# A change to a kernel

A Trainium2 kernel in raw Bass. Each change is traced through the code before it is run; then its result is given, and at the end why.

## The inputs

The reference program's inputs, by name, type and shape:

~~~text
L0_attn_a_x: float32 [2, 1024, 128]
L0_attn_a_W_qk: float32 [128, 2048]
L0_attn_a_W_out: float32 [1024, 128]
L0_attn_b_W_in: float32 [128, 512]
L0_attn_b_b_in: float32 [512]
L0_attn_b_conv_w: float32 [256, 3]
L0_attn_b_conv_b: float32 [256]
L0_attn_b_W_dt: float32 [256, 64]
L0_attn_b_b_dt: float32 [64]
L0_attn_b_W_B: float32 [256, 64]
L0_attn_b_b_B: float32 [64]
L0_attn_b_W_C: float32 [256, 64]
L0_attn_b_b_C: float32 [64]
L0_attn_b_W_si: float32 [64, 256]
L0_attn_b_b_si: float32 [256]
L0_attn_b_D: float32 [256]
L0_attn_b_W_out: float32 [256, 128]
L0_attn_b_b_out: float32 [128]
L0_ffn_gate_w: float32 [128, 16]
L0_ffn_gate_b: float32 [16]
L0_ffn_shared_wg: float32 [128, 64]
L0_ffn_shared_wu: float32 [128, 64]
L0_ffn_shared_wd: float32 [64, 128]
L0_ffn_experts_wg: float32 [16, 128, 64]
L0_ffn_experts_wu: float32 [16, 128, 64]
L0_ffn_experts_wd: float32 [16, 64, 128]
~~~

## The kernel

This version passes the check below. Parts that the changes do not touch are left out, as marked.

~~~python
from contextlib import ExitStack
import concourse.bass as bass
from concourse import mybir
FP32 = mybir.dt.float32
F32R = mybir.dt.float32r
BF16 = mybir.dt.bfloat16
I32 = mybir.dt.int32
ALU = mybir.AluOpType
ACT = mybir.ActivationFunctionType
AX = mybir.AxisListType
P = 128
BATCH, SEQ, D = 2, 1024, 128
TOKENS = BATCH * SEQ
TILES = TOKENS // P
BANK = 512
GROUPS = TOKENS // BANK
PER = BANK // P
EPS = 1e-5
HEADS, DH = 16, 64
# ... lines 20 to 22 left out
MASKED = -3.0e38
# ... lines 24 to 26 left out
def wait(eng, sem, value):
    if not isinstance(value, int) or value > 0:
        eng.wait_ge(sem, value)
def bcast(ap, n):
    return ap.unsqueeze(2).to_broadcast([ap.shape[0], ap.shape[1], n])
class Scope:
    def __init__(self, nc, tag):
        self.nc, self.tag, self.stack = nc, tag, ExitStack()
# ... lines 35 to 39 left out
    def sb(self, name, shape, dt=FP32):
        return self.stack.enter_context(self.nc.sbuf_tensor(f"{self.tag}_{name}", shape, dt))
    def ps(self, name, n=1):
        banks = [self.stack.enter_context(self.nc.psum_tensor(f"{self.tag}_{name}{i}", [P, BANK], FP32))
                 for i in range(n)]
        return banks if n > 1 else banks[0]
    def sem(self, name):
        return self.stack.enter_context(self.nc.semaphore(f"{self.tag}_{name}"))
def row_statistics(dve, stats, moments, x, small, count, done):
    for t in range(x.shape[1]):
        last = dve.bn_stats(stats[:, t, :], x[:, t, :])
    last.then_inc(small, 1)
    dve.wait_ge(small, count + 1)
    for t in range(x.shape[1]):
        last = dve.bn_aggr(moments[:, t, :], stats[:, t, :])
    last.then_inc(done, 1)
    return count + 1
def scale_rows(dve, out, x, moments, rstd, done):
# ... lines 58 to 140 stand in the diff
         [(3, 4, 8)], [(4, 4, 8)], [(5, 5, 8), (7, 7, 8)]]
NSLOT = len(SLOTS)
MAX_FILLS = [[(0, 0, 1, 0), (1, 0, 2, P)], [(3, 0, 4, 0)], [(2, 0, 3, 0)], [(4, 0, 4, 0)], [(5, 0, 4, 0)],
             [(6, 4, 7, 0)], [(6, 0, 4, 0)], [(7, 0, 4, 0)], [(4, 4, 5, 0), (5, 4, 6, P)], [(7, 4, 8, 0)]]
NMAX = len(MAX_FILLS)
BURSTS = [[(0, 0), (1, 0), (2, 0), (1, 1)], [(3, 0), (2, 1)], [(4, 0)], [(5, 0), (6, 0)], [(7, 0), (8, 0), (8, 1)]]
NBURST = len(BURSTS)
ROUNDS = [[("M", 0), ("S", 0), ("M", 1)], [("mask", 1), ("M", 2), ("S", 1), ("S", 2), ("M", 3)],
          [("M", 4), ("S", 3), ("S", 4), ("M", 5)], [("M", 6), ("S", 5), ("S", 6), ("M", 7)],
          [("mask", 7), ("M", 8), ("S", 7), ("S", 8), ("M", 9)]]
DIAGONAL = [slot for slot in range(NSLOT) if any(a == j for j, a, _ in SLOTS[slot])]
FIRST_OF_HALF = {0: 0, 1: 1}
BURST_OF = [max(r for r, b in enumerate(BURSTS) if any(s == slot for s, _ in b)) for slot in range(NSLOT)]
SUM_NEEDS = [1, 0, 1, 2, 4, 2, 5, 6, 7, 8, 8]
# ... lines 155 to 163 stand in the diff
            if r == 0 and more:
                uses.append(("T", unit + 1, 0))
            uses += [(what, unit if what == "S" else unit + 1, n) for what, n in row if what == "S" or what == "M" and more]
# ... lines 167 to 173 stand in the diff
        def two(name, dt=F32R):
            return [s.sb(f"{name}{u}", [P, SEQ], dt) for u in range(2)]
        qh, ql, kh, kl, m_rows = two("qh"), two("ql"), two("kh"), two("kl"), two("m_rows")
        probs = s.sb("probs", [P, 2, NSLOT * BANK])
        sums = k.x[:, :, :].rearrange("p t d -> p (t d)").rearrange("p (l q) -> p l q", l=2)
        k_nat = [s.sb(f"k_nat{u}", [P, QT, P]) for u in range(3)]
        k_t = k.room[:, 0:SEQ]
# ... lines 181 to 192 left out
        ring = [s.stack.enter_context(nc.psum_tensor(f"at_ring{i}", [P, 2, BANK], FP32)) for i in range(3)]
        out_ps, misc = s.ps("out"), s.ps("misc")
        consts, cleared = s.sem("consts"), s.sem("cleared")
        w_loaded, w_split = s.sem("w_loaded"), s.sem("w_split")
        proj_ready, hi_done, kt_done = s.sem("proj_ready"), s.sem("hi_done"), s.sem("kt_done")
        k_low, q_low = s.sem("k_low"), s.sem("q_low")
        knat_ps_ready, knat_done = s.sem("knat_ps_ready"), s.sem("knat_done")
        max_ready, max_taken, row_max_done = s.sem("max_ready"), s.sem("max_taken"), s.sem("row_max_done")
        rows_ps_ready, rows_done = s.sem("rows_ps_ready"), s.sem("rows_done")
        scores_ready, exp_done, av_done, summed = s.sem("scores_ready"), s.sem("exp_done"), s.sem("av_done"), s.sem("summed_up")
        den_ready, ln_done, inv_done, out_used = s.sem("den_ready"), s.sem("ln_done"), s.sem("inv_done"), s.sem("out_used")
        inv_spread = [s.sem(f"inv_spread{h}") for h in range(2)]
# ... lines 205 to 211 left out
        def pair(what, unit, n=0):
            return ring[number[(what, unit, n)] % 3]
        def pair_free(pe, what, unit, n=0):
# ... lines 215 to 220 left out
            if before == "M":
                pe.wait_ge(max_taken, NMAX * u + m + 1)
# ... lines 223 to 233 left out
        def keys_low(eng, unit):
            eng.wait_ge(hi_done, 2 * unit + 1)
            eng.tensor_tensor(kl[unit % 2][:, :], k_t, kh[unit % 2][:, :].bitcast(FP32), ALU.subtract).then_inc(k_low, 1)
        def load_w(sp, p):
            wait(sp, w_split, 2 * p)
            sp.dma_start(w_raw[:, :, :], wq_view[:, :, p * P:(p + 1) * P]).then_inc(w_loaded, 16)
        def split_w(pool, p):
            pool.wait_ge(w_loaded, 16 * (p + 1))
            wait(pool, proj_ready, 4 * (p - 1))
            pool.tensor_copy(w_hi[p % 2][:, :, :], w_raw[:, :, :]).then_inc(w_split, 1)
            pool.wait_ge(w_split, 2 * p + 1)
# ... lines 245 to 251 stand in the diff
            pool.memset(after_query[:, :], 0.0).then_inc(consts, 1)
            pool.wait_ge(consts, 4)
            pool.affine_select(out=after_query[:, BANK - P:BANK], in_=after_query[:, BANK - P:BANK], compare_op=ALU.is_ge,
                               fill=MASKED, base=0, pattern=[[-1, P]], channel_multiplier=1).then_inc(consts, 1)
            pool.wait_ge(consts, 5)
            for l in range(2):
                pool.affine_select(out=eye2[rows(l), :, :], in_=eye2[rows(l), :, :], compare_op=ALU.not_equal, fill=1.0,
                                   base=0, pattern=[[DH, 2], [-1, P]], channel_multiplier=1).then_inc(consts, 1)
                pool.affine_select(out=mask2[rows(l), :, :], in_=mask2[rows(l), :, :], compare_op=ALU.is_ge, fill=MASKED,
# ... lines 261 to 275 stand in the diff
                def spread(g, half):
                    n, w = 2 * g + half, BANK // 2
                    sp.wait_ge(inv_done, n + 1)
                    wait(sp, out_used, n - 1)
                    for l in range(2):
                        for c in range(2):
# ... lines 282 to 287 stand in the diff
                        load_w(sp, unit // 2 + 2)
                    if unit:
                        spread(unit - 1, 1)
                    if unit < UNITS - 1:
                        spread(unit, 0)
                sp.wait_ge(knat_ps_ready, UNITS)
                sp.wait_ge(k_low, UNITS)
                load_w_out(sp)
            @block.gpsimd
            def _(pool):
                def add_up(unit, n):
# ... lines 299 to 324 left out
                    elif n == 8:
                        done = more(4, 8, 7, 0)
                    elif n == 9:
                        done = more(5, 8, 8, 0)
# ... lines 329 to 339 stand in the diff
            def _(act):
                def keys_high(unit):
                    act.wait_ge(proj_ready, 2 * unit + 1)
                    if unit:
                        act.wait_ge(knat_ps_ready, unit)
                        act.wait_ge(k_low, unit)
                    bank = pair("K", unit)[:, :, :].rearrange("p h c -> p (h c)")
                    act.activation(k_t, bank, ACT.Copy).then_inc(kt_done, 1)
                    act.activation(kh[unit % 2][:, :], bank, ACT.Copy).then_inc(hi_done, 1)
                def queries_high(unit):
                    act.wait_ge(proj_ready, 2 * unit + 2)
                    bank = pair("Q", unit)[:, :, :].rearrange("p h c -> p (h c)")
                    act.activation(qh[unit % 2][:, :], bank, ACT.Copy).then_inc(hi_done, 1)
# ... lines 353 to 358 left out
                def invert(g, half):
                    n = 2 * g + half
                    act.wait_ge(den_ready, dens(g, half + 1))
                    wait(act, inv_spread[half], SPREADS * 16 * g)
                    if g < UNITS - 1:
                        to, den = inv_q[half][:, :], misc[:, 0:BANK // 2]
                    else:
                        to, den = inv[half][:, :], misc[:, :]
                        wait(act, out_used, n - 1)
                    act.activation(to, den, ACT.Ln).then_inc(ln_done, 1)
                    act.wait_ge(ln_done, n + 1)
                    act.activation(to, to, ACT.Exp, scale=-1.0).then_inc(inv_done, 1)
                def exponentials(unit, slot):
                    act.wait_ge(scores_ready, 2 * (NSLOT * unit + slot) + 2)
                    if unit:
                        act.wait_ge(av_done, 2 * (NBURST * (unit - 1) + BURST_OF[slot]) + 2)
# ... lines 375 to 385 stand in the diff
                    more = unit + 1 < UNITS
                    for r, row in enumerate(ROUNDS):
                        if r == 0 and more:
                            natural_keys(unit + 1)
                        if r == 1 and unit:
                            invert(unit - 1, 1)
                        if r == 3:
                            invert(unit, 0)
# ... lines 394 to 401 left out
            def _(dve):
                def queries_low(unit):
                    dve.wait_ge(hi_done, 2 * unit + 2)
                    bank = pair("Q", unit)[:, :, :].rearrange("p h c -> p (h c)")
                    dve.tensor_tensor(ql[unit % 2][:, :], bank, qh[unit % 2][:, :].bitcast(FP32), ALU.subtract)\
                       .then_inc(q_low, 1)
                def maxima(unit, m):
                    dve.wait_ge(max_ready, 2 * (NMAX * unit + m) + 2)
# ... lines 410 to 421 left out
                def join_maxima(unit):
                    dve.wait_ge(max_taken, NMAX * (unit + 1))
                    wait(dve, rows_ps_ready, 2 * unit)
                    dve.reduce_max(row_max[:, :, 0:QT], half_max[:, :, :, :], AX.X).then_inc(row_max_done, 1)
                def max_rows(unit):
                    dve.wait_ge(rows_ps_ready, 2 * unit + 2)
                    dve.tensor_tensor(m_rows[unit % 2][:, :].rearrange("r (i q) -> r i q", i=QT),
                                      misc[:, 0:P].unsqueeze(1).to_broadcast([P, QT, P]), bcast(neg_pick[:, :], P), ALU.mult)\
                       .then_inc(rows_done, 1)
                def scale_out(g, half):
                    if g < UNITS - 1:
                        dve.wait_ge(inv_spread[half], SPREADS * 16 * (g + 1))
                    else:
                        dve.wait_ge(inv_done, 2 * g + half + 1)
                    dve.wait_ge(av_done, 2 * (NBURST * g + (NBURST if half else 1)))
# ... lines 437 to 457 stand in the diff
                            if what == "M" and more:
                                maxima(unit + 1, m)
                        if r == 0 and unit and more:
                            keys_low(dve, unit + 1)
                        if r == NBURST - 1:
# ... lines 463 to 468 left out
                            if unit + 2 < UNITS:
                                queries_low(unit + 2)
                for half in range(2):
                    scale_out(UNITS - 1, half)
            @block.tensor
            def _(pe):
                def project(unit, what):
                    p, a = unit // 2, int(what == "K")
# ... lines 477 to 482 stand in the diff
                        pe.matmul(out, w_hi[p % 2][:, a, :], k.xlo[:, c], start=False, stop=False)
                        last = pe.matmul(out, w_lo[p % 2][:, a, :], k.xhi[:, c], start=False, stop=True)
                    last.then_inc(proj_ready, 1)
                def turn_keys(unit):
                    pe.wait_ge(kt_done, unit + 1)
                    pair_free(pe, "T", unit)
                    for j in range(QT):
                        for l in range(2):
                            last = pe.transpose(pair("T", unit)[:, l, j * DH:(j + 1) * DH], k_t[rows(l), j * P:(j + 1) * P],
                                                k.ident[rows(l), rows(l)])
                    last.then_inc(knat_ps_ready, 1)
# ... lines 494 to 519 left out
                def scores(unit, slot):
# ... lines 521 to 526 left out
                    for seg, (j, a, b) in enumerate(SLOTS[slot]):
                        q, keys, o = slice(a * P, b * P), slice(j * P, (j + 1) * P), at_slot(slot, seg) - slot * BANK
                        to = [out[:, l, o:o + (b - a) * P] for l in range(2)]
# ... lines 530 to 543 left out
                def outputs(g, r):
# ... lines 545 to 549 left out
                    pe.wait_ge(exp_done, NSLOT * g + max(slot for slot, _ in BURSTS[r]) + 1)
# ... lines 551 to 560 left out
                def denominators(g, half):
                    pe.wait_ge(summed, NSUM * g + HALF_SUMS[half])
                    if half:
                        pe.wait_ge(rows_done, min(g + 2, UNITS))
                    wait(pe, ln_done, 2 * g + half)
                    for l in range(2):
                        if g == UNITS - 1:
                            pe.matmul(misc[rows(l), :], ones[:, :], sums[:, l, half * BANK:(half + 1) * BANK],
                                      start=True, stop=True).then_inc(den_ready, 1)
                            continue
                        for c in range(2):
# ... lines 572 to 589 stand in the diff
                        if r == 0 and unit < UNITS:
                            turn_max(unit)
                        if unit:
                            outputs(unit - 1, r)
# ... lines 594 to 599 left out
                        if r == 0 and more:
                            turn_keys(unit + 1)
# ... lines 602 to 613 left out
RING = 2
# ... lines 615 to 618 left out
PREPARE = dict(statistics=-21, root=-17, norm=-14, residual=-13, turn=-12, high=-12,
               low=-12, logits=-10, sigmoid=-9, natural=-8, route1=-8, route2=-8, route3=-7, turn_w=-5, w_high=-5)
# ... lines 621 to 630 left out
        for piece in pieces:
# ... lines 632 to 644 left out
class GroupNorm:
    def __init__(self, s, tag):
        self.xn = s.sb(f"{tag}_xn", [P, PER, D])
        self.stats, self.moments = s.sb(f"{tag}_stats", [P, PER, 6]), s.sb(f"{tag}_moments", [P, PER, 2])
        self.sd, self.rstd = [s.sb(f"{tag}_{n}", [P, PER]) for n in ("sd", "rstd")]
        self.small, self.varied, self.rooted, self.normed, self.turned, self.high, self.low = [
            s.sem(f"{tag}_{n}") for n in ("small", "varied", "rooted", "normed", "turned", "high", "low")]
    def statistics(self, dve, n, x):
        row_statistics(dve, self.stats, self.moments, x, self.small, 2 * n, self.varied)
    def norm(self, dve, n, x):
        dve.wait_ge(self.rooted, n + 1)
        dve.reciprocal(self.rstd[:, :], self.sd[:, :]).then_inc(self.small, 1)
        dve.wait_ge(self.small, 2 * n + 2)
        wait(dve, self.turned, n)
        scale_rows(dve, self.xn, x, self.moments, self.rstd, self.normed)
    def low_part(self, dve, n, lo, hi, bank):
        dve.wait_ge(self.high, n + 1)
        dve.tensor_tensor(lo, bank[:, :], hi.bitcast(FP32), ALU.subtract).then_inc(self.low, 1)
    def root(self, act, n, eps):
        act.wait_ge(self.varied, n + 1)
        act.activation(self.sd[:, :], self.moments[:, :, 1], ACT.Sqrt, bias=eps[:, :]).then_inc(self.rooted, 1)
    def high_part(self, act, n, hi, bank):
        act.wait_ge(self.turned, n + 1)
        act.activation(hi, bank[:, :], ACT.Copy).then_inc(self.high, 1)
    def turn(self, pe, n, bank, ident):
        pe.wait_ge(self.normed, n + 1)
        for t in range(PER):
            last = pe.transpose(bank[:, t * P:(t + 1) * P], self.xn[:, t, :], ident[:, :])
        last.then_inc(self.turned, 1)
def mixture(nc, tag, k, f, source, source_ready=None, load_x=None, weights=None, next_norm=False, store=None, ahead_of=None, first=None):
    with Scope(nc, tag) as s:
        g_ps, u_ps, acc, misc = s.ps("g", RING), s.ps("u", RING), s.ps("acc"), s.ps("misc", 2)
# ... lines 677 to 681 left out
        wb_loaded = [s.sem(f"wb_loaded{r}") for r in range(SPREAD)]
        g_ready, u_ready = s.sem("g_ready"), s.sem("u_ready")
        gated, weighted = s.sem("gated"), s.sem("weighted")
        hid_ready, down_done, acc_used, stored = s.sem("hid_ready"), s.sem("down_done"), s.sem("acc_used"), s.sem("stored")
        x_loaded = [s.sem(f"x_loaded{n}") for n in range(GROUPS if load_x else 0)]
        sourced, added, summed = s.sem("sourced"), s.sem("added"), s.sem("summed")
        before, after = first or GroupNorm(s, "before"), GroupNorm(s, "after") if next_norm else None
# ... lines 689 to 696 left out
        logit_ready, scored, nat_ready, nat_read = [s.sem(n) for n in ("logit_ready", "scored", "nat_ready", "nat_read")]
        route_step, w_ready, wt_ready, wt_done, wt_stored = [
            s.sem(n) for n in ("route_step", "w_ready", "wt_ready", "wt_done", "wt_stored")]
        wt_far = nc.dram_tensor(f"{tag}_wt_far", [2, EXPERTS, BANK], FP32)
        if weights:
# ... lines 702 to 704 left out
            loaded, split, padded, low_split, iota_made = [
                s.sem(n) for n in ("loaded", "split", "padded", "low_split", "iota_made")]
        def grp(t, n):
            return t[:, n * PER:(n + 1) * PER, :]
        def cols(n):
            return slice(n * BANK, (n + 1) * BANK)
# ... lines 711 to 723 left out
        with nc.Block() as block:
            @block.tensor
            def _(pe):
# ... lines 727 to 807 left out
            def _(act):
# ... lines 809 to 814 left out
                def emit(piece, n, kind):
                    norm = before if kind == "prepare" else after
# ... lines 817 to 843 left out
            def _(dve):
                count = [0]
# ... lines 846 to 862 left out
                def emit(piece, n, kind):
                    norm = before if kind == "prepare" else after
# ... lines 865 to 929 left out
            def _(pool):
# ... lines 931 to 956 left out
            if True:
                @block.sync
                def _(sp):
# ... lines 960 to 995 left out
class StateSpaceWeights:
    def __init__(self, s, ins):
        KT = INNER // P
        self.ins, self.loaded, self.w_in_loaded = ins, s.sem("ssm_loaded"), s.sem("ssm_w_in_loaded")
        self.scaled, self.split = s.sem("ssm_scaled"), s.sem("ssm_split")
        self.w_main, self.tap_row = s.sb("w_main", [P, INNER]), s.sb("tap_row", [P, INNER, TAPS])
        self.b_row, self.edge = s.sb("b_row", [2, INNER]), s.sb("edge", [2, INNER])
        wide = [P, TAPS + 1, INNER]
        self.w_raw, self.w_hi, self.w_lo = s.sb("w_raw", wide), s.sb("w_hi", wide, F32R), s.sb("w_lo", wide, F32R)
        self.b_in = s.sb("b_in", [P, 2 * KT])
        self.conv_w, self.conv_b, self.skip = s.sb("conv_w", [P, KT, TAPS]), s.sb("conv_b", [P, KT]), s.sb("skip", [P, KT])
        self.bias = s.sb("bias", [P, KT])
        self.w_s = {n: s.sb(f"w_{n}", [P, KT, STATE]) for n in ("dt", "B", "C")}
        self.b_s = {n: s.sb(f"b_{n}", [P, 1]) for n in ("dt", "B", "C")}
        self.w_si, self.b_si = s.sb("w_si", [P, INNER]), s.sb("b_si", [P, KT])
        self.w_out, self.b_out = s.sb("w_out", [P, KT, D]), s.sb("b_out", [P, D])
        self.count = 0
    def load(self, sp):
# ... lines 1014 to 1019 left out
        ins = self.ins
# ... lines 1021 to 1054 left out
SSM_BANKS = 4
WARM = 13
def state_space(nc, k, v, z, source, first):
    KT = INNER // P
    LATE = GROUPS - 1
    with Scope(nc, "ss") as s:
        ring, st_ps, turn_ps = s.ps("ring", SSM_BANKS), s.ps("st", 3), s.ps("turn")
        w_s, b_s, w_si, b_si, b_out = v.w_s, v.b_s, v.w_si, v.b_si, v.b_out
        used = [0]
        def room(n):
# ... lines 1065 to 1073 left out
        stats, moments = s.sb("stats", [P, 2, rows, 6]), s.sb("moments", [P, 2, rows, 2])
        sd, rstd = [s.sb(n, [P, 2, rows]) for n in ("sd", "rstd")]
# ... lines 1076 to 1081 left out
        varied, rooted, normed, yt_ready, yt_done = [
            s.sem(n) for n in ("varied", "rooted", "normed", "yt_ready", "yt_done")]
# ... lines 1084 to 1086 left out
        def bank(what, i):
# ... lines 1088 to 1106 left out
        def half(h):
# ... lines 1108 to 1111 left out
        with nc.Block() as block:
            @block.gpsimd
            def _(pool):
                pool.wait_ge(v.loaded, v.count)
                pool.wait_ge(late.normed, 1)
                each = b_out[:, :].unsqueeze(1).to_broadcast([P, TILES, D])
                pool.tensor_tensor(k.x[:, :, :], k.x[:, :, :], each, ALU.add).then_inc(biased, 1)
                for i in range(2 * SETS):
                    h, b, c = tile(i)
                    pool.wait_ge(xs_done, i + 1)
                    pool.tensor_scalar(z[c][:, tokens(b, h)], xs[c][:, tokens(b, h)], v.skip[:, c:c + 1],
                                       b_si[:, c:c + 1], ALU.mult, ALU.add).then_inc(skipped, 1)
                for i, n in ((1, 2), (3, 4), (SETS, SETS + 1), (SETS + 2, SETS + 2)):
                    h, b, c = out_tile(i)
                    pool.wait_ge(closed, n)
                    pool.wait_ge(gate_done, SETS * (h + 1))
                    pool.tensor_tensor(z[c][:, tokens(b, h)], z[c][:, tokens(b, h)], sg[c][:, tokens(b, h)], ALU.mult)
            @block.tensor
            def _(pe):
# ... lines 1131 to 1231 left out
            def _(act):
                def use_main(i):
                    _, _, c = tile(i)
# ... lines 1235 to 1240 left out
                def use_gate(i):
                    h, b, c = tile(i)
                    act.wait_ge(gate_ready, i + 1)
                    act.activation(sg[c][:, tokens(b, h)], bank("gate", i)[:, :], ACT.Sigmoid,
                                   bias=v.b_in[:, KT + c:KT + c + 1]).then_inc(gate_done, 1)
# ... lines 1246 to 1249 left out
                def root(h):
                    act.preload_act_table_set("sqrt_and_others")
                    act.wait_ge(varied, h + 1)
                    act.activation(sd[:, h, :], moments[:, h, :, 1], ACT.Sqrt, bias=k.eps[:, :]).then_inc(rooted, 1)
                    act.preload_act_table_set("sigmoid_and_others")
                def copy(h):
                    act.wait_ge(yt_ready, h + 1)
                    act.activation(yt[:, half(h)], turn_ps[:, :], ACT.Copy).then_inc(yt_done, 1)
# ... lines 1258 to 1260 left out
                act.wait_ge(v.loaded, v.count)
# ... lines 1262 to 1286 left out
            def _(dve):
                count = [0]
                def then(ins):
                    count[0] += 1
                    ins.then_inc(link, 1)
                    dve.wait_ge(link, count[0])
                def edges():
                    taps = v.tap_row[0:2, :, :]
                    dve.scalar_tensor_tensor(out=v.edge[:, :], in0=taps[:, :, 1], scalar=k.ident[0:2, 0:1],
                                             in1=taps[:, :, 0], op0=ALU.mult, op1=ALU.add).then_inc(edged, 1)
                    dve.wait_ge(edged, 1)
                    dve.scalar_tensor_tensor(out=v.edge[:, :], in0=v.edge[:, :], scalar=-1.0, in1=v.b_row[:, :],
                                             op0=ALU.mult, op1=ALU.mult).then_inc(edged, 1)
                def biases():
                    w = v.conv_w
                    dve.tensor_tensor(v.bias[:, :], w[:, :, 0], w[:, :, 1], ALU.add).then_inc(summed_up, 1)
                    dve.wait_ge(summed_up, 1)
                    dve.tensor_tensor(v.bias[:, :], v.bias[:, :], w[:, :, 2], ALU.add).then_inc(summed_up, 1)
                    dve.wait_ge(summed_up, 2)
                    dve.tensor_tensor(v.bias[:, :], v.bias[:, :], v.b_in[:, 0:KT], ALU.mult).then_inc(summed_up, 1)
                    dve.wait_ge(summed_up, 3)
                    dve.tensor_tensor(v.bias[:, :], v.bias[:, :], v.conv_b[:, :], ALU.add).then_inc(summed_up, 1)
                    dve.wait_ge(summed_up, 4)
                def silu(i):
                    h, b, c = tile(i)
                    dve.wait_ge(main_sig, i + 1)
                    dve.scalar_tensor_tensor(out=xs[c][:, tokens(b, h)], in0=bank("main", i)[:, :], scalar=v.bias[:, c:c + 1],
                                             in1=sig[i % 2], op0=ALU.add, op1=ALU.mult).then_inc(xs_done, 1)
                def scan(h):
# ... lines 1316 to 1324 left out
                    dve.scalar_tensor_tensor(out=y[:, r], in0=st_ps[2][:, :], scalar=b_s["C"][:, :],
                                             in1=state[:, r], op0=ALU.add, op1=ALU.mult).then_inc(y_done, 1)
                natural = turn_ps[:, :].rearrange("p (t s) -> p t s", s=STATE)
                def statistics(h):
                    dve.wait_ge(nat_ready, h + 1)
                    count[0] = row_statistics(dve, stats[:, h, :, :], moments[:, h, :, :], natural, link, count[0], varied)
                def norm(h):
                    dve.wait_ge(varied, h + 1)
                    then(dve.tensor_tensor(y_c[:, h, :, :], natural, bcast(moments[:, h, :, 0], STATE), ALU.subtract))
                    dve.wait_ge(rooted, h + 1)
                    then(dve.reciprocal(rstd[:, h, :], sd[:, h, :]))
                    dve.tensor_tensor(y_c[:, h, :, :], y_c[:, h, :, :], bcast(rstd[:, h, :], STATE), ALU.mult)\
                       .then_inc(normed, 1)
# ... lines 1338 to 1351 left out
                dve.wait_ge(v.loaded, v.count)
# ... lines 1353 to 1384 left out
                for i in (SETS + 1, SETS + 3):
                    multiply(i, 2 * SETS, bank("out", i)[:, :], 2 * SETS)
class Box:
    pass
def hybrid_block_kernel(nc, ins, out):
    x_view = ins["attn_a_x"].rearrange("b (t p) d -> p (b t) d", p=P)
    out_view = out.rearrange("b (t p) d -> p (b t) d", p=P)
    def pick(prefix):
        return {n[len(prefix):]: a for n, a in ins.items() if n.startswith(prefix)}
    with Scope(nc, "all") as s:
        k = Box()
        k.x = s.sb("x", [P, TILES, D])
        k.xhi = s.sb("xhi", [P, TOKENS], F32R)
# ... lines 1398 to 1416 stand in the diff
            w_out_loaded = a1.sem("w_out_loaded")
# ... lines 1418 to 1424 stand in the diff
    KT = INNER // P
    k.xr = r.sb("xr", [P, TILES, D])
    f = Box()
    shape = [P, EXPERTS + 2, INTER]
    f.wg_hi, f.wg_lo = r.sb("wg_hi", shape, F32R), r.sb("wg_lo", shape, F32R)
    f.wu_hi, f.wu_lo = r.sb("wu_hi", shape, F32R), r.sb("wu_lo", shape, F32R)
    f.wd = r.sb("wd", [P, STEPS, D])
# ... lines 1432 to 1434 left out
    f.iota = r.sb("iota", [P, PER, EXPERTS])
    ssm = StateSpaceWeights(r, pick("attn_b_"))
    with Scope(nc, "m1w"):
# ... lines 1438 to 1443 left out
        mixture(nc, "m1", k, f, attention_out, source_ready=lambda pe: pe.wait_ge(w_out_loaded, 16), load_x=load_x,
# ... lines 1445 to 1455 left out
def kernel(**inputs):
# ... lines 1457 to 1460 left out
    arrays, ins = {}, {}
    for name, a in inputs.items():
        a = np.ascontiguousarray(a)
        arrays[f"in_{name}"] = a
        ins[name[len("L0_"):]] = nc.dram_tensor(f"in_{name}", a.shape, mybir.dt.from_np(a.dtype),
# ... lines 1466 to 1470 left out
~~~

## The check

Each version is built for the chip and then run in the instruction-level simulator with its race detector on. The run must end, and the outputs must be finite and agree with the reference within bounds. A version can fail by a data race, a semaphore race, a deadlock, NaN or inf, wrong values, a read of memory that it has not written, or a refusal by the build. The simulator fills memory that was never written with NaN and refuses most reads of bytes that still belong to an earlier tile. The race detector takes semaphore waits and drains, with what follows from them, as order. Queue order serves between TensorE's matmuls and transposes, except in the row-tile case below; on another engine it does not order a compute instruction's write after an earlier compute instruction's read, whatever the distance. It also counts as data races, when nothing orders them, two engines on one PSUM bank and 32-partition quadrant, reads included; two matmuls from different row tiles of one tiling mode into one bank and quadrant; and two Pool instructions in which different Q7 cores both read or both write the same 16 partitions, the cores being counted from each operand's start partition. A wait on an engine's compute instruction covers its earlier compute instructions. Most reads of SBUF or PSUM bytes last written under another tensor's name are refused, padding included.

## Change 1, to the kernel above

~~~diff
--- before.py
+++ after.py
@@ -58,83 +58,55 @@
     for t in range(x.shape[1]):
         last = dve.tensor_scalar(out[:, t, :], x[:, t, :], moments[:, t, 0:1], rstd[:, t:t + 1], ALU.subtract, ALU.mult)
     last.then_inc(done, 1)
-def layernorm_transposed(nc, s, k, load, banks, xn, sync_first, vector_first, gpsimd_work):
+class InputNorm:
     EARLY = GROUPS // BATCH
-    tp = banks
-    stats = s.sb("stats", [P, TILES, 6])
-    moments = s.sb("moments", [P, TILES, 2])
-    sd = s.sb("sd", [P, TILES])
-    rstd = s.sb("rstd", [P, TILES])
-    x_loaded = [s.sem(f"x_loaded{n}") for n in range(GROUPS)]
-    small, varied, rooted, normed = s.sem("small"), s.sem("varied"), s.sem("rooted"), s.sem("normed")
-    inverted = s.sem("inverted")
-    transposed, high, low = s.sem("transposed"), s.sem("high"), s.sem("low")
-    def grp(t, n):
+    def __init__(self, s, k, turned, xn, bank):
+        self.k, self.tp, self.xn, self.bank = k, turned, xn, bank
+        self.stats, self.moments = s.sb("stats", [P, TILES, 6]), s.sb("moments", [P, TILES, 2])
+        self.sd, self.rstd = s.sb("sd", [P, TILES]), s.sb("rstd", [P, TILES])
+        self.loaded = [s.sem(f"x_loaded{n}") for n in range(GROUPS)]
+        self.small, self.varied, self.rooted, self.inverted, self.normed, self.transposed, self.high, self.low = [
+            s.sem(n) for n in ("small", "varied", "rooted", "inverted", "normed", "transposed", "high", "low")]
+    def grp(self, t, n):
         return t[:, n * PER:(n + 1) * PER, :]
-    def cols(t, n):
+    def cols(self, t, n):
         return t[:, n * PER:(n + 1) * PER]
-    def norm(eng, n):
-        eng.wait_ge(inverted, n + 1)
-        scale_rows(eng, grp(xn, n), grp(k.x, n), grp(moments, n), cols(rstd, n), normed)
-    def turn(pe, n):
-        pe.wait_ge(normed, n + 1)
+    def load(self, sp, n, x_view):
+        sp.dma_start(self.grp(self.k.x, n), self.grp(x_view, n)).then_inc(self.loaded[n], 16)
+    def statistics(self, dve, n):
+        dve.wait_ge(self.loaded[n], 16)
+        row_statistics(dve, self.grp(self.stats, n), self.grp(self.moments, n), self.grp(self.k.x, n), self.small, n, self.varied)
+    def root(self, act, n):
+        act.wait_ge(self.varied, n + 1)
+        act.activation(self.cols(self.sd, n), self.grp(self.moments, n)[:, :, 1], ACT.Sqrt, bias=self.k.eps[:, :])\
+           .then_inc(self.rooted, 1)
+    def invert(self, dve, n):
+        dve.wait_ge(self.rooted, n + 1)
+        to = self.cols(self.rstd if n >= self.EARLY else self.bank, n)
+        dve.reciprocal(to, self.cols(self.sd, n)).then_inc(self.inverted, 1)
+    def norm(self, eng, n):
+        eng.wait_ge(self.inverted, n + 1)
+        x, to, moments = self.grp(self.k.x, n), self.grp(self.xn, n), self.grp(self.moments, n)
+        if n >= self.EARLY:
+            return scale_rows(eng, to, x, moments, self.cols(self.rstd, n), self.normed)
+        for t in range(PER):
+            last = eng.scalar_tensor_tensor(out=to[:, t, :], in0=x[:, t, :], scalar=moments[:, t, 0:1],
+                                            in1=self.cols(self.bank, n)[:, t:t + 1].to_broadcast([P, D]),
+                                            op0=ALU.subtract, op1=ALU.mult)
+        last.then_inc(self.normed, 1)
+    def turn(self, pe, n):
+        pe.wait_ge(self.normed, n + 1)
         for j in range(PER):
-            last = pe.transpose(tp[n % EARLY][:, j * P:(j + 1) * P], xn[:, n * PER + j, :], k.ident[:, :])
-        last.then_inc(transposed, 1)
-    def high_part(act, n):
-        act.wait_ge(transposed, n + 1)
-        act.activation(k.xhi[:, n * BANK:(n + 1) * BANK], tp[n % EARLY][:, :], ACT.Copy).then_inc(high, 1)
-    def low_part(dve, n):
-        dve.wait_ge(high, n + 1)
+            last = pe.transpose(self.tp[n % self.EARLY][:, j * P:(j + 1) * P], self.xn[:, n * PER + j, :], self.k.ident[:, :])
+        last.then_inc(self.transposed, 1)
+    def high_part(self, act, n):
+        act.wait_ge(self.transposed, n + 1)
+        act.activation(self.k.xhi[:, n * BANK:(n + 1) * BANK], self.tp[n % self.EARLY][:, :], ACT.Copy).then_inc(self.high, 1)
+    def low_part(self, dve, n):
+        dve.wait_ge(self.high, n + 1)
         c = slice(n * BANK, (n + 1) * BANK)
-        dve.tensor_tensor(k.xlo[:, c], tp[n % EARLY][:, :], k.xhi[:, c].bitcast(FP32), ALU.subtract).then_inc(low, 1)
-    with nc.Block() as block:
-        @block.sync
-        def _(sp):
-            load(sp, x_loaded)
-            sync_first(sp)
-        @block.gpsimd
-        def _(pool):
-            gpsimd_work(pool)
-        @block.vector
-        def _(dve):
-            count = [0]
-            def statistics(n):
-                dve.wait_ge(x_loaded[n], 16)
-                count[0] = row_statistics(dve, grp(stats, n), grp(moments, n), grp(k.x, n), small, count[0], varied)
-            def invert(n):
-                dve.wait_ge(rooted, n + 1)
-                dve.reciprocal(cols(rstd, n), cols(sd, n)).then_inc(inverted, 1)
-            for n in range(EARLY):
-                statistics(n)
-            for n in range(EARLY):
-                invert(n)
-                norm(dve, n)
-            for n in range(EARLY, GROUPS):
-                statistics(n)
-            vector_first(dve)
-            for n in range(EARLY):
-                low_part(dve, n)
-            for n in range(EARLY, GROUPS):
-                invert(n)
-        @block.scalar
-        def _(act):
-            act.wait_ge(k.ident_made, 2)
-            for n in range(GROUPS):
-                act.wait_ge(varied, n + 1)
-                act.activation(cols(sd, n), grp(moments, n)[:, :, 1], ACT.Sqrt, bias=k.eps[:, :]).then_inc(rooted, 1)
-            for n in range(EARLY):
-                high_part(act, n)
-        @block.tensor
-        def _(pe):
-            for n in range(EARLY):
-                turn(pe, n)
-    def later(piece):
-        def issue(eng):
-            for n in range(EARLY, GROUPS):
-                piece(eng, n)
-        return issue
-    return later(norm), later(turn), later(high_part), later(low_part), low
+        dve.tensor_tensor(self.k.xlo[:, c], self.tp[n % self.EARLY][:, :], self.k.xhi[:, c].bitcast(FP32), ALU.subtract)\
+           .then_inc(self.low, 1)
 HALF = QT // 2
 UNITS = PAIRS * BATCH
 SLOTS = [[(0, 0, 4)], [(1, 1, 4), (3, 3, 4)], [(2, 2, 4), (6, 6, 8)], [(0, 4, 8)], [(1, 4, 8)], [(2, 4, 8)],
@@ -155,9 +127,11 @@
 NSUM = len(SUM_NEEDS)
 HALF_SUMS = [4, NSUM]
 SPREADS = 8
+WARM_FIRST = 16
 SUMMED_AT = [1, 2, 5, 4, 4, 6, 7, 8, 10]
 def ring_uses():
-    uses = [("K", 0, 0), ("Q", 0, 0), ("T", 0, 0)] + [("M", 0, m) for m in range(NMAX)] + [("K", 1, 0), ("Q", 1, 0)]
+    uses = [("K", 0, 0), ("Q", 0, 0)] + [("M", 0, m) for m in range(3)] + [("T", 0, 0)] + \
+        [("M", 0, m) for m in range(3, NMAX)] + [("K", 1, 0), ("Q", 1, 0)]
     for unit in range(UNITS):
         more = unit + 1 < UNITS
         for r, row in enumerate(ROUNDS):
@@ -167,7 +141,7 @@
             if r == NBURST - 1 and unit + 2 < UNITS:
                 uses += [("K", unit + 2, 0), ("Q", unit + 2, 0)]
     return uses
-def attention(nc, k, w_qk, load_x, load_w_out):
+def attention(nc, k, w_qk, x_view, load_w_out):
     uses = ring_uses()
     number = {use: i for i, use in enumerate(uses)}
     with Scope(nc, "at") as s:
@@ -245,7 +219,11 @@
             pool.tensor_tensor(w_lo[p % 2][:, :, :], w_raw[:, :, :], w_hi[p % 2][:, :, :].bitcast(FP32),
                                ALU.subtract).then_inc(w_split, 1)
         def set_up(pool):
-            split_w(pool, 0)
+            pool.memset(k.eps[:, :], EPS).then_inc(k.ident_made, 1)
+            pool.memset(k.ident[:, :], 0.0).then_inc(k.ident_made, 1)
+            pool.wait_ge(k.ident_made, 2)
+            pool.affine_select(out=k.ident[:, :], in_=k.ident[:, :], compare_op=ALU.not_equal, fill=1.0,
+                               base=0, pattern=[[-1, P]], channel_multiplier=1).then_inc(k.ident_made, 1)
             pool.memset(eye2[:, :, :], 0.0).then_inc(consts, 1)
             pool.memset(mask2[:, :, :], 0.0).then_inc(consts, 1)
             pool.memset(neg_pick[:, :], 0.0).then_inc(consts, 1)
@@ -261,15 +239,16 @@
                                    base=0, pattern=[[DH, 2], [-1, P]], channel_multiplier=1).then_inc(consts, 1)
                 pool.affine_select(out=neg_pick[rows(l), :], in_=neg_pick[rows(l), :], compare_op=ALU.not_equal, fill=-1.0,
                                    base=0, pattern=[[-1, QT]], channel_multiplier=1).then_inc(consts, 1)
+            pool.wait_ge(consts, 11)
+            split_w(pool, 0)
         def clear(dve):
             dve.memset(ones_r[:, :].bitcast(FP32), 1.0).then_inc(cleared, 1)
             dve.memset(ones[:, :], 1.0).then_inc(cleared, 1)
             dve.memset(row_max[:, :, :], 0.0).then_inc(cleared, 1)
             dve.memset(half_max[:, :, :, :], MASKED).then_inc(cleared, 1)
         room = k.attn_t[:, 0:TOKENS].rearrange("p (t d) -> p t d", t=TILES)
-        norm_rest, turn_rest, high_rest, low_rest, x_low = layernorm_transposed(
-            nc, s, k, load_x, [out_ps, misc], room,
-            lambda sp: load_w(sp, 0), clear, set_up)
+        norm = InputNorm(s, k, [out_ps, misc], room, ring[2][:, 0, 0:TILES])
+        EARLY = InputNorm.EARLY
         with nc.Block() as block:
             @block.sync
             def _(sp):
@@ -282,6 +261,11 @@
                             for d in range(2):
                                 sp.dma_start(inv[half][quarter(l, d), c * w:(c + 1) * w], inv_q[half][quarter(l, c), :])\
                                   .then_inc(inv_spread[half], 16)
+                for n in range(EARLY):
+                    norm.load(sp, n, x_view)
+                load_w(sp, 0)
+                for n in range(EARLY, GROUPS):
+                    norm.load(sp, n, x_view)
                 load_w(sp, 1)
                 for unit in range(UNITS):
                     if unit % 2 == 0 and unit // 2 + 2 < PAIRS:
@@ -329,11 +313,15 @@
                     else:
                         done = more(7, 8, 8, 1)
                     done.then_inc(summed, 1)
-                norm_rest(pool)
+                set_up(pool)
+                for n in range(EARLY, GROUPS):
+                    norm.norm(pool, n)
                 keys_low(pool, 0)
                 for unit in range(UNITS):
                     if unit % 2 == 0 and unit // 2 + 1 < PAIRS:
                         split_w(pool, unit // 2 + 1)
+                    if unit == 0:
+                        keys_low(pool, 1)
                     for n in range(NSUM):
                         add_up(unit, n)
             @block.scalar
@@ -375,11 +363,20 @@
                         act.wait_ge(summed, NSUM * (unit - 1) + SUMMED_AT[slot] + 1)
                     act.activation(probs[:, :, slot * BANK:(slot + 1) * BANK], pair("S", unit, slot)[:, :, :], ACT.Exp,
                                    scale=BETA).then_inc(exp_done, 1)
+                act.preload_act_table_set("sqrt_and_others")
+                act.wait_ge(k.ident_made, 1)
+                for n in range(EARLY):
+                    norm.root(act, n)
+                for n in range(EARLY):
+                    norm.high_part(act, n)
+                norm.root(act, EARLY)
+                keys_high(0)
+                norm.root(act, EARLY + 1)
+                queries_high(0)
                 act.preload_act_table_set("natural_log_exp_and_others")
-                keys_high(0)
-                queries_high(0)
                 natural_keys(0)
-                high_rest(act)
+                for n in range(EARLY, GROUPS):
+                    norm.high_part(act, n)
                 keys_high(1)
                 queries_high(1)
                 for unit in range(UNITS):
@@ -437,21 +434,35 @@
                     at = (g // BATCH) * TOKENS + (g % BATCH) * SEQ + half * BANK
                     dve.tensor_tensor(k.attn_t[:, at:at + BANK], out_ps[:, :], inv[half][:, :], ALU.mult)\
                        .then_inc(out_used, 1)
-                queries_low(0)
-                dve.wait_ge(consts, 11)
+                clear(dve)
+                for n in range(EARLY):
+                    norm.statistics(dve, n)
+                for n in range(EARLY):
+                    norm.invert(dve, n)
+                    norm.norm(dve, n)
+                norm.low_part(dve, 0)
+                norm.statistics(dve, EARLY)
+                norm.low_part(dve, 1)
+                norm.invert(dve, EARLY)
+                norm.statistics(dve, EARLY + 1)
+                norm.invert(dve, EARLY + 1)
+                dve.wait_ge(consts, 5)
                 for m in range(NMAX):
+                    if m == 1:
+                        queries_low(0)
                     if m == NMAX // 2:
-                        low_rest(dve)
+                        for n in range(EARLY, GROUPS):
+                            norm.low_part(dve, n)
                     maxima(0, m)
                 join_maxima(0)
-                queries_low(1)
-                keys_low(dve, 1)
+                dve.wait_ge(consts, 11)
                 for unit in range(UNITS):
                     more = unit + 1 < UNITS
                     for r, row in enumerate(ROUNDS):
                         if r == 0:
                             if unit == 0:
                                 max_rows(0)
+                                queries_low(1)
                             if unit:
                                 scale_out(unit - 1, 0)
                         for what, m in row:
@@ -477,6 +488,8 @@
                     pe.wait_ge(w_split, 2 * p + 2)
                     pair_free(pe, what, unit)
                     for half in range(2):
+                        if unit < BATCH:
+                            pe.wait_ge(norm.low, BATCH * unit + half + 1)
                         at = (unit % BATCH) * SEQ + half * BANK
                         c, out = slice(at, at + BANK), pair(what, unit)[:, half, :]
                         pe.matmul(out, w_hi[p % 2][:, a, :], k.xhi[:, c], start=True, stop=False)
@@ -572,18 +585,31 @@
                             at = half * BANK + c * BANK // 2
                             pe.matmul(misc[quarter(l, c), 0:BANK // 2], ones[:, 0:DH // 2], sums[:, l, at:at + BANK // 2],
                                       start=True, stop=True).then_inc(den_ready, 1)
+                def warm(n):
+                    for _ in range(n):
+                        pe.matmul(misc[:, 0:P], k.ident[:, :], k.ident[:, :], start=True, stop=True)
+                pe.wait_ge(k.ident_made, 3)
+                warm(WARM_FIRST)
+                norm.turn(pe, 0)
+                warm(2)
+                norm.turn(pe, 1)
                 project(0, "K")
                 project(0, "Q")
-                turn_keys(0)
-                pe.wait_ge(consts, 11)
                 pe.wait_ge(cleared, 4)
                 for m in range(NMAX):
-                    if m == NMAX // 2:
-                        turn_rest(pe)
+                    if m == 3:
+                        turn_keys(0)
+                    if m == NMAX // 2 - 1:
+                        for n in range(EARLY, GROUPS):
+                            norm.turn(pe, n)
                     max_scores(0, m)
-                pe.wait_ge(x_low, GROUPS)
+                    if m == NMAX - 3:
+                        pe.wait_ge(norm.low, GROUPS)
+                    if m >= NMAX - 3:
+                        warm(3)
                 project(1, "K")
                 project(1, "Q")
+                pe.wait_ge(consts, 11)
                 for unit in range(UNITS + 1):
                     more = unit + 1 < UNITS
                     for r, row in enumerate(ROUNDS):
@@ -1398,19 +1424,7 @@
         k.xlo = s.sb("xlo", [P, TOKENS], F32R)
         k.ident = s.sb("ident", [P, P])
         k.eps = s.sb("eps", [P, 1])
-        k.ident_made = ident_made = s.sem("ident_made")
-        with nc.Block() as block:
-            @block.gpsimd
-            def _(pool):
-                pool.memset(k.eps[:, :], EPS).then_inc(ident_made, 1)
-                pool.memset(k.ident[:, :], 0.0).then_inc(ident_made, 1)
-                pool.wait_ge(ident_made, 2)
-                pool.affine_select(out=k.ident[:, :], in_=k.ident[:, :], compare_op=ALU.not_equal, fill=1.0,
-                                   base=0, pattern=[[-1, P]], channel_multiplier=1)
-        def load_x(sp, sems):
-            for n in range(GROUPS):
-                sp.dma_start(k.x[:, n * PER:(n + 1) * PER, :], x_view[:, n * PER:(n + 1) * PER, :])\
-                  .then_inc(sems[n], 16)
+        k.ident_made = s.sem("ident_made")
         with Scope(nc, "a1") as a1:
             k.attn_t = a1.sb("attn_t", [P, PAIRS * BATCH * SEQ])
             k.room = a1.sb("room", [P, PAIRS * D])
@@ -1418,7 +1432,11 @@
             def load_w_out(sp):
                 sp.dma_start(k.room[:, :].rearrange("r (p n) -> r p n", p=PAIRS),
                              ins["attn_a_W_out"].rearrange("(p r) n -> r p n", r=P)).then_inc(w_out_loaded, 16)
-            attention(nc, k, ins["attn_a_W_qk"], load_x, load_w_out)
+            attention(nc, k, ins["attn_a_W_qk"], x_view, load_w_out)
+            def load_x(sp, sems):
+                for n in range(GROUPS):
+                    sp.dma_start(k.x[:, n * PER:(n + 1) * PER, :], x_view[:, n * PER:(n + 1) * PER, :])\
+                      .then_inc(sems[n], 16)
             with Scope(nc, "rest") as r:
                 rest(nc, k, r, ins, pick, load_x, w_out_loaded, out_view)
 def rest(nc, k, r, ins, pick, load_x, w_out_loaded, out_view):
~~~

### Trace

1. Hunks in diff order.
 - `InputNorm` replaces `layernorm_transposed` and its Block. Early reciprocals go to a PSUM slice.
 - `ring_uses` puts ("T",0,0) after three M uses.
 - `set_up` gains eps and ident, and `split_w(pool, 0)` goes last after a wait on `consts`.
 - The x loads move into the main sync stream.
 - Pool runs set_up, norm 2 and 3, keys_low 0, then keys_low 1 in unit 0.
 - ACT runs roots, high parts, keys and queries interleaved.
 - DVE runs clear, statistics, norms, low parts; `queries_low(0)` sits at m=1 and `queries_low(1)` after max_rows(0).
 - PE gains waits on `norm.low`, warm matmuls on `misc`, and a moved turn_keys; the `consts` wait is later.
 - The ident Block goes; `load_x` moves.

2. Removed Blocks. They ordered ident/eps, the cleared buffers, x, xhi and xlo. Is each order replaced? Eps is the first increment of `ident_made`; ACT waits for 1, and both increments up to 2 come from Pool in order. The ident affine_select follows `pool.wait_ge(k.ident_made, 2)` and makes 3; PE waits for 3 before warm. The four memsets of `clear` make `cleared` 4; PE waits for 4 before `max_scores(0, 0)`, and DVE's `maxima` waits on `max_ready`, so row_max and half_max are ordered for DVE also. Replaced in each case.

3. Statistics. EARLY = 4//2 = 2. `row_statistics(..., self.small, n, ...)` waits for small n+1, and calls run n = 0,1,2,3, one increment each: 1,2,3,4. `invert` no longer touches `small`. The counts agree.

4. PSUM reciprocals. `ring[2][:, 0, 0:TILES]` is [128,16] fp32, so the write is 4 bytes wide, as the Trainium skill's PSUM page requires of VectorE. `in1` is the only PSUM tensor input; `x` and the scalar are in SBUF. invert(0) fills columns 0:4, invert(1) 4:8, and norm waits for `inverted` n+1. Does PE touch ring[2] while DVE reads? Uses are K0=0, Q0=1, M0=2, so M0 is first there. `project(0, "K")` waits for `norm.low` 1 and 2; DVE issues low_part(0) and (1) after both norms. Ordered.

5. Two producers of `normed`. DVE makes 1 and 2, Pool 3 and 4. Could Pool's arrive early? norm(2) on Pool waits for `inverted` 3, a DVE instruction issued after norm(1), and a wait on it covers the earlier ones. No semaphore race.

6. out_ps and misc. turn(0) uses out_ps, warm(2) and turn(1) use misc, all on TensorE in order. At m=4, turn(2) and turn(3) overwrite both; PE already holds `norm.low` >= 2, and each low_part waited for `high`, so ACT's reads are covered too. The late warm at m=7,8,9 follows `pe.wait_ge(norm.low, GROUPS)`, i.e. 4, so ACT and DVE have finished with misc. The next misc user is turn_max on PE. No bank conflict follows.

7. Ring numbering. Uses: K0 0, Q0 1, M0..M2 2..4, T0 5, M3..M9 6..12, K1 13, Q1 14. PE calls turn_keys(0) at m==3, before max_scores(3), which matches. T0 sits in ring 2 after M0 (max_taken 1). M1 follows K0, M2 follows Q0, M5 (8) follows T0. The body of `pair_free` is partly left out, but works from `number`.

8. Deadlock at the start. ACT: root 0,1, high 0,1, root 2, keys_high(0), root 3, queries_high(0). DVE: low 0, statistics 2, low 1, invert 2, statistics 3, invert 3. root(2) needs varied 3, which follows low 0, which needs high 1: met. root(3) stands behind keys_high(0), which needs project(0,"K"), which needs low 2 and w_split 2: both earlier on their engines. `split_w(pool, 0)` needs w_loaded 16, and the third DMA on sync has no wait. invert(3) therefore completes.

9. `queries_low(0)` after maxima(0). M2 reuses Q0's ring 1, and max_ready for M0 comes before it. Would max_scores(0,0) itself need q_low? Its body is left out. In the steady loop DVE issues `maxima(unit + 1, m)` for M 0 and 1 before `keys_low(dve, unit + 1)`, so the maxima there cannot wait on the key low parts; that suggests maxima come from high parts alone, though the query side is not printed.

10. Middle trip. At m=4, PE waits for normed 4, supplied by Pool after inverted 4. turn(2) then lets ACT run high_part(2), issued after natural_keys(0), whose knat_ps_ready came at m=3. DVE at m=5 takes low 2 and 3. Max_scores(5) needs T0's bank freed by natural_keys, which waits on nothing later. PE reaches m=7 and gets low 4. No cycle.

11. keys_low(1) on Pool. k_low gets 1 and 2 from Pool, later ones from DVE. DVE's keys_low(2) needs hi_done 5, and ACT's keys_high(2) waits for k_low 2 first, so increments are ordered and k_t is not overwritten early. Pool's wait for hi_done 3 needs project(1,"K"), which does not need Pool's later work.

12. queries_low(1) after max_rows(0). Q1 is use 14 (ring 2); next on ring 2 is S(0,0), use 17. turn_max(0) precedes it on PE, so max_rows can finish, then q_low 2. T1 (15) and M(1,0) (16) use other rings. Closed by the PE order.

13. Constants. after_query's affine_select makes consts 5, and DVE waits for 5 before maxima; the rest make 5+6 = 11, waited for by DVE before max_rows (neg_pick) and by PE before the unit loop. Whether max_scores reads eye2 or mask2 is not printed; the mask work is named in ROUNDS, after the wait.

14. k.x as `sums`. Pool's add_up overwrites x after Pool's own norm reads. The chain normed, turn, high, low, project(1), scores, exp orders it through PE and ACT.

15. Weighing: no printed line gives a fault. The riskiest new access is the DVE reciprocal kept in ring[2], closed by `pe.wait_ge(norm.low, BATCH * unit + half + 1)`. The remaining doubt is the unprinted max_scores waits. The forecast is that it passes.

Verdict before the run: it passes the check (chance of passing: 80 in 100).

### Result

The version passed the check. It also gave the right result on a Trainium2 chip.

## Why change 1 passed

A near version failed with a data race:

~~~text
RaceCondition: Serialization hazard (Pool instruction with Q7 core 0 reading SBUF partitions 64-79 then Pool instruction with Q7 core 4 reading SBUF partitions 64-79): the earlier instruction is Pool instruction #19 and engine Pool is only synchronized with Pool instructions through #13 when the current instruction issues; two Q7 cores both reading, or both writing, the same 16 SBUF partitions at the same time can corrupt data and hang the Pool engine (seen on trn2 hardware). Make the Pool engine wait for the earlier instruction's completion before it issues the current one.
Earlier instruction:
[cut]
~~~

From that version to this one:

~~~diff
--- before.py
+++ after.py
@@ -240,4 +240,5 @@
                 pool.affine_select(out=neg_pick[rows(l), :], in_=neg_pick[rows(l), :], compare_op=ALU.not_equal, fill=-1.0,
                                    base=0, pattern=[[-1, QT]], channel_multiplier=1).then_inc(consts, 1)
+            pool.wait_ge(consts, 11)
             split_w(pool, 0)
         def clear(dve):
~~~

The easiest place to break is Pool's hand-over inside `set_up`. The change moves `split_w(pool, 0)` from the front to the end, behind the loop of `affine_select` on `rows(l)`.

The settled rule decides the case: Q7 cores are counted from the operand's start partition. The message and the check name the hazard, two cores both reading or both writing the same 16 partitions. The last `affine_select` starts at partition 64 (likely the `rows(1)` call on `neg_pick`), so core 0 reads 64-79. The `tensor_copy` in `split_w` spans all 128 partitions, so its core 4 reads 64-79, though of another tensor. `pool.wait_ge(w_loaded, 16 * (p + 1))` waits for a DMA and orders no Pool work.

The added `pool.wait_ge(consts, 11)` closes this. Four memsets, one `after_query` select and six selects in the loop make 11, so all six have finished. Without it the message reports Pool synchronized through #13 with #19 outstanding. A gap of six fits the loop exactly, which makes #19 likely its last select; the message does not name the pair. The two versions differ in that wait alone.

In the passing kernel `split_w` stood first and `set_up` ended its own Block, so the Block's end likely separated the selects from later full-width Pool work. The chip run of this version gave the right result; the near version on a chip is not run.

The trace in hindsight. The outcome was right, but the deciding risk was never tested: step 1 lists `split_w(pool, 0)` "last after a wait on `consts`", and no later step asks what that wait guards. Step 13 counts 5+6 = 11 correctly, yet names only the DVE and PE waits.

Step 15 is false in "The riskiest new access is the DVE reciprocal": the near version's race is Pool's #19 against the `split_w` that follows. Step 2's list, "ident/eps, the cleared buffers, x, xhi and xlo", leaves out the Pool-to-Pool order after the selects. Step 3 is false in "no longer touches `small`": the removed `invert` did not touch it either, since its reciprocal incremented `inverted` alone. The counts given there still hold.

Steps 7, 9, 10 and 13 lean on left-out bodies (`pair_free`, `max_scores`, `natural_keys`). The pass settles their doubts for the simulator run.

To carry over. When a full-width Pool instruction is moved behind Pool instructions that start at partition 64, count the Q7 cores from each operand's start partition and look for a wait on the earlier ones' completion, even where the tensors differ.
